# A change to a kernel

A Trainium2 kernel in raw Bass. Each change is traced through the code before it is run; then its result is given, and at the end why.

## The inputs

The reference program's inputs, by name, type and shape:

~~~text
x: float32 [8, 512, 256]
ctx_1024: float32 [8, 1024, 256]
mask_BxSxS2_bk0: bool [8, 512, 1024]
L0_xattn_w_q: float32 [256, 256]
L0_xattn_w_k: float32 [256, 256]
L0_xattn_w_v: float32 [256, 256]
L0_xattn_w_o: float32 [256, 256]
L0_ffn_w_router: float32 [256]
L0_ffn_W_qkv: float32 [768, 256]
L0_ffn_W_out: float32 [256, 256]
L0_ffn_g1: float32 [256]
L0_ffn_g2: float32 [256]
L0_ffn_W1: float32 [682, 256]
L0_ffn_W2: float32 [682, 256]
L0_ffn_W3: float32 [256, 682]
~~~

## The kernel

This version passes the check below. Parts that the changes do not touch are left out, as marked.

~~~python
from contextlib import ExitStack
import concourse.bass as bass
from concourse import mybir
P = 128
B = 8
S = 512
SK = 1024
D = 256
H = 16
HD = D // H
HV = HD + 1
KC = D // P
QT = S // P
KT = SK // P
WORDS = SK // 4
M2 = 2
H8 = H // M2
G = 4
HG = H // G
STEPS = G * KT
N_PAIR = 3
CAP = 128
DFF = 682
FT = 6
BIG = 2.0 ** 30
DEN_LOW, DEN_HIGH = 2.0 ** -60, 2.0 ** 60
LN_EPS = 1e-5
RMS_EPS = 1e-6
F32 = mybir.dt.float32
BF16 = mybir.dt.bfloat16
U8 = mybir.dt.uint8
I32 = mybir.dt.int32
ALU = mybir.AluOpType
ACT = mybir.ActivationFunctionType
AX = mybir.AxisListType
MISC = 7
BANK_FIRST = {"xT0": 0, "xT1": 1, "K00": 2, "K01": 4, "Q0": 5, "valid": MISC}
BANK_LAST = {"wo": 0, "rows": 0, "spread": 4, "rank0": 4, "rank1": 4, "rank2": 4, "rank3": 4, "gather": 0, "hidT": 7, "k,q": 0, "v": 7, "pv": 7, "wout": 0,
             "hid2T": 1, "flag": 6, "u0": 7, "w0": 0, "u1": 1, "w1": 2, "down": 3}
FS_STEP = 17
PE_SLOT = [("P", "K00:1", 0, False), ("F", "wo0", 1, False), ("F", "wo1", 2, False), ("P", "V0", 3, True),
# ... lines 42 to 45 left out
           ("F", "pv", 20, False), ("P", "V3", 21, False), ("F", "wout", 22, False), ("P", "K10", 23, False), ("F", "hid2T", 24, False),
           ("F", "u0", 25, False), ("F", "w0", 26, False), ("F", "u1", 27, False), ("F", "w1", 28, False),
           ("F", "down:0", 29, False), ("F", "down:1", 30, False), ("X", "K00:0", 31, False)]
ACT_SLOT = [("P", "K00", 0), ("P", "K11", 5), ("F", "spread", 6), ("P", "xT0", 7), ("P", "xT1", 8), ("F", "hidT", 14),
            ("F", "v", FS_STEP), ("F", "fs", FS_STEP), ("P", "K01", 19), ("P", "differ", 21), ("P", "K10", 23), ("F", "hid2T", 24),
            ("F", "u0", 25), ("F", "u1", 27)]
DVE_ORDER = [("A", "norm3"), ("F", "wo0"), ("F", "wo1"), ("P", "V0"), ("F", "y"), ("P", "stats"), ("P", "xn"), ("F", "order0"),
             ("F", "order1"), ("N", "norm0"), ("F", "order2"), ("F", "order3"), ("P", "Q0"), ("P", "V1"), ("F", "selected"), ("P", "Q1"),
             ("F", "base"), ("F", "q"), ("N", "norm1a"), ("F", "k"), ("N", "norm1b"), ("P", "V2"), ("F", "pv"), ("P", "V3"), ("F", "wout"),
             ("N", "norm2"), ("F", "u0"), ("F", "w0"), ("F", "u1"), ("F", "w1"), ("F", "down")]
PE_SLOT_0 = [("I", "V0", 0, False), ("I", "V1", 1, False), ("I", "K10", 2, False),
             ("I", "V2", 3, False), ("I", "K11", 4, False), ("I", "V3", 5, False), ("I", "Q1", 6, False), ("P", "K00:0", 8, False),
# ... lines 58 to 67 left out
POOL_ORDER = [("F", "var"), ("P", "var"), ("F", "scatter"), ("F", "rms0"), ("F", "causal"), ("F", "rms1"), ("P", "differ"), ("F", "add")]
PE_FFN = ["wo", "spread", "gather", "hidT", "k,q", "v", "fs", "pv", "wout", "hid2T", "flag", "u0", "u1", "w0",
          "w1", "down:0", "down:1"]
ACT_FFN = ["rows", "hidT", "v", "fs", "hid2T", "u0", "u1"]
DVE_FFN = ["wo", "score", "rank0", "rank1", "rank2", "rank3", "gather", "check all", "k,q", "last base", "pv", "wout", "check", "u0", "u1", "w0", "w1",
           "down"]
POOL_FFN = ["root", "rms0", "causal", "rms1", "add"]
SPARE = { "spread": 13, "gather": 14, "hidT": 10, "pv": 14, "wout": 6, "hid2T": 10}
SPARE_FIRST = 18
SPARE_Q0 = 2
PE_FFN_MAX = ["wo0", "wo1", "spread", "gather", "hidT", "kq", "v", "sc0", "sc1", "sc2", "sc3", "pT0", "pT1", "pT2", "pT3",
              "pv", "wout", "hid2T", "u0", "w0", "u1", "w1", "down"]
ACT_FFN_MAX = ["spread", "hidT", "v", "exp0", "exp1", "pT0", "pT1", "pT2", "pT3", "hid2T", "u0", "u1"]
DVE_FFN_MAX = ["wo0", "wo1", "y", "rank0", "rank1", "rank2", "rank3", "gather", "base", "kq", "sc0", "sc1", "soft0", "sc2", "sc3", "soft1",
               "pv", "wout", "u0", "w0", "u1", "w1", "down"]
POOL_FFN_MAX = ["var", "rms0", "rms1", "add"]
def program(nc, io, out):
    with ExitStack() as top:
        sb = lambda name, shape, dt=F32: top.enter_context(nc.sbuf_tensor(name, shape, dt))
        sem = lambda name: top.enter_context(nc.semaphore(name))
        pair_bank = [top.enter_context(nc.psum_tensor(f"pair_bank{i}", [P, 2, 512], F32)) for i in range(N_PAIR)]
        o_bank = top.enter_context(nc.psum_tensor("o_bank", [P, 512], F32))
        m_bank = top.enter_context(nc.psum_tensor("m_bank", [P, 512], F32))
        bank = [pair_bank[i // 2][:, i % 2] for i in range(2 * N_PAIR)] + [o_bank[:], m_bank[:]]
# ... lines 92 to 94 left out
        before = sb("before", [P, QT, S], BF16)
        block_of = sb("block_of", [P, H8])
        parity = sb("parity", [P, 2])
        causal = sb("causal", [P, CAP])
        neg_half = sb("neg_half", [P, QT])
        wq, wk, wv = (sb(n, [P, KC, D]) for n in ("wq_sb", "wk_sb", "wv_sb"))
        wo = sb("wo", [P, KC, D])
        wqkv = sb("wqkv", [P, KC, 3 * D])
        wout = sb("wout", [P, KC, D])
        w1, w2 = (sb(n, [P, KC, FT * P]) for n in ("w1", "w2"))
        w3 = sb("w3", [P, FT, D])
        wr_b, g1_b, g2_b = (sb(n, [P, D]) for n in ("wr_b", "g1_b", "g2_b"))
        valid = sb("valid", [P, B, KT])
        all_valid = sb("all_valid", [P, KT])
        ctx_in = sb("ctx_in", [P, KC, SK])
        x_in = sb("x_in", [P, QT, D])
        mask_in = sb("mask_in", [P, QT, SK], U8)
        mask_words = mask_in[:].rearrange("p t k -> p (t k)").bitcast(I32)
        k_sb = [sb(f"k_sb{i}", [P, M2, SK]) for i in range(2)]
# ... lines 114 to 119 left out
        xn = sb("xn", [P, QT, D])
        xn_t = sb("xn_t", [P, KC, S])
        o_blk = sb("o_blk", [P, S])
        o_nrm = sb("o_nrm", [P, S])
        o_t = sb("o_t", [P, KC, S])
        inv_all = sb("inv_all", [P, B * G, S // 32])
        x1 = sb("x1", [P, QT, D])
# ... lines 127 to 141 left out
        in_order = nc.dram_tensor("in_order", [CAP, D + 1], F32, kind="Internal").ap()
# ... lines 143 to 145 left out
        hid = sb("hid", [P, D])
        hid_t = sb("hid_t", [P, KC, CAP])
        hid2_t = sb("hid2_t", [P, KC, CAP])
        k_f = sb("k_f", [P, M2, CAP])
        q_f = sb("q_f", [P, M2, 2, CAP])
        v_s = sb("v_s", [P, H * HV + 16])
        p_f = sb("p_f", [P, HG, M2, 2, CAP])
        p_head = lambda h: p_f[:, h % H8 // 2, h // H8, h % 2]
        inv_f = sb("inv_f", [P, B, S // 32])
        f_nrm = sb("f_nrm", [P, KC, QT, 32])
        os_t = sb("os_t", [P, KC, CAP])
        att = sb("att", [P, D])
        half_tanh = [sb(f"half_tanh{r}", [P, 3 * P]) for r in range(2)]
        silu2 = [sb(f"silu2{r}", [P, 3 * P]) for r in range(2)]
        gate = sb("gate", [P, FT, P])
        differs = sb("differs", [P, B])
        checks = sb("checks", [P, 3])
        flags = sb("flags", [1, 3])
        flags_i = sb("flags_i", [1, 1], I32)
        w_in = {n: sem(f"{n}_in") for n in ("wk", "wv", "wq", "ffn_w", "rows", "ctx_half")}
        before_set, spare_done = sem("before_set"), sem("spare_done")
        consts, w_zero, w_perm, valid_ready, valid_t = (
            sem("consts"), sem("w_zero"), sem("w_perm"), sem("valid_ready"), sem("valid_t"))
        ctx_ready, ctx_free, x_ready, x_free = sem("ctx_ready"), sem("ctx_free"), sem("x_ready"), sem("x_free")
        mask_ready, mask_free, differ_ready = sem("mask_ready"), sem("mask_free"), sem("differ_ready")
        var_ready, rstd_ready, xn_ready, xT_sb = sem("var_ready"), sem("rstd_ready"), sem("xn_ready"), sem("xT_sb")
        k_sb_ready, v_sb_ready, q_sb_ready = sem("k_sb_ready"), sem("v_sb_ready"), sem("q_sb_ready")
        bank_free = [sem(f"bank_free{i}") for i in range(8)]
        done = {n: sem(f"{n}_done") for n in (
            "K", "V", "xT", "Q", "wo", "spread", "gather", "hidT", "kq", "v", "sc", "pT", "pv", "wout", "hid2T", "u",
            "w", "down", "flag")}
        s_ready, s_free = [sem(f"s_ready{i}") for i in range(N_PAIR)], [sem(f"s_free{i}") for i in range(N_PAIR)]
        o_ready, o_free, o_t_ready = sem("o_ready"), sem("o_free"), sem("o_t_ready")
        xres_in, x1_free = sem("xres_in"), sem("x1_free")
        var2_ready, rstd2_ready = sem("var2_ready"), sem("rstd2_ready")
        score_ready, all_ready, sel_ready, added, add_done = (
            sem("score_ready"), sem("all_ready"), sem("sel_ready"), sem("added"), sem("add_done"))
        rows_read, rows_copied = sem("rows_read"), sem("rows_copied")
        place_ready, rows_placed, xtok_in = sem("place_ready"), sem("rows_placed"), sem("xtok_in")
        ms_ready, rms_ready, hid_ready, hidT_sb = sem("ms_ready"), sem("rms_ready"), sem("hid_ready"), sem("hidT_sb")
        v_s_ready, kq_sb, pf_ready, pf_causal = sem("v_s_ready"), sem("kq_sb"), sem("pf_ready"), sem("pf_causal")
        os_ready, hid2_ready, hid2T_sb = sem("os_ready"), sem("hid2_ready"), sem("hid2T_sb")
        tanh_ready, tanh_free, gate_ready, delta_ready = (
            sem("tanh_ready"), sem("tanh_free"), sem("gate_ready"), sem("delta_ready"))
        base_ready, base_stored, checks_ready = sem("base_ready"), sem("base_stored"), sem("checks_ready")
        by_head = lambda t: t[:, 0:H * HV].rearrange("p (h c) -> p h c", c=HV)
        def load_ctx(sp, b):
            sp.wait_ge(ctx_free, 2)
            sp.sem_inc(ctx_free, -2)
            sp.dma_start(ctx_in[:], io["ctxT"][b].rearrange("(c p) k -> p c k", p=P)).then_inc(ctx_ready, 16)
        def load_x(sp, b):
            sp.wait_ge(x_free, 1)
            sp.sem_inc(x_free, -1)
            sp.dma_start(x_in[:], io["x"][b].rearrange("(t p) d -> p t d", p=P)).then_inc(x_ready, 16)
        def load_residual(sp, b):
            sp.wait_ge(x1_free, 1)
            sp.sem_inc(x1_free, -1)
            sp.dma_start(x1[:], io["x"][b].rearrange("(t p) d -> p t d", p=P)).then_inc(xres_in, 16)
        def load_mask(sp, b):
            sp.wait_ge(mask_free, 1)
            sp.sem_inc(mask_free, -1)
            sp.dma_start(mask_in[:], io["mask"][b].rearrange("(t p) k -> p t k", p=P)).then_inc(mask_ready, 16)
        def store(sp, b):
            sp.wait_ge(base_ready, 1)
            sp.sem_inc(base_ready, -1)
            sp.dma_start(out[b].rearrange("(t p) d -> p t d", p=P), base[:]).then_inc(base_stored, 16)
        def load_selected(sp, n):
            sp.wait_ge(rows_placed, 16 * QT * (n + 1))
            sp.dma_start(x_tok[:], in_order[:]).then_inc(xtok_in, 16)
        def transposes(dst, srcs):
            for n, src in enumerate(srcs):
                last = nc.tensor.transpose(dst[:, n * P:(n + 1) * P], src, ident[:])
            return last
        strips = [slice(j, j + 32) for j in range(0, P, 32)]
        def product(dst, pairs, begins=True, ends=True):
            for n, (a, c) in enumerate(pairs):
                for j in strips:
                    last = nc.tensor.matmul(dst[j], a[:, j], c, start=(begins and n == 0),
                                            stop=(ends and n == len(pairs) - 1))
            return last
        def share(part, n):
            return range(n) if part is None else range(part * n // 2, (part + 1) * n // 2)
        def spare_products(n, dst):
            for k in range(n):
                last = nc.tensor.matmul(dst, before[:, 0, 0:P], before[:, 1], start=True, stop=True)
            return last
        def take_bank(pe, i):
            pe.wait_ge(bank_free[i], 1)
            pe.sem_inc(bank_free[i], -1)
            return bank[i]
        def pe_project(pe, stage, i, part=None):
# ... lines 237 to 271 left out
        def pe_ffn(pe, stage, i, part=None):
# ... lines 273 to 306 left out
            elif stage == "hidT":
                pe.wait_ge(hid_ready, 1)
                pe.sem_inc(hid_ready, -1)
                dst = take_bank(pe, i)
                transposes(dst, [hid[:, c * P:(c + 1) * P] for c in range(KC)]).then_inc(done["hidT"], 1)
            elif stage in ("q", "k"):
                if stage == "q":
# ... lines 314 to 338 left out
            elif stage == "v":
                dst = take_bank(pe, i)
                product(dst[:, 0:D], [(hid_t[:, c], wqkv[:, c, 2 * D:3 * D]) for c in range(KC)]).then_inc(done["v"], 1)
            elif stage == "pv":
                pe.wait_ge(pf_causal, 1)
# ... lines 344 to 359 left out
            elif stage == "hid2T":
                pe.wait_ge(hid2_ready, 1)
                pe.sem_inc(hid2_ready, -1)
                dst = take_bank(pe, i)
                transposes(dst, [x_res[:, c * P:(c + 1) * P] for c in range(KC)]).then_inc(done["hid2T"], 1)
            elif stage in ("u0", "u1", "w0", "w1"):
                r = int(stage[1])
                if stage == "u0":
                    pe.wait_ge(hid2T_sb, 1)
                    pe.sem_inc(hid2T_sb, -1)
                w = w1 if stage[0] == "u" else w2
                dst = take_bank(pe, i)
                for f in range(3):
                    last = product(dst[:, f * P:(f + 1) * P],
                                   [(w[:, c, (3 * r + f) * P:(3 * r + f + 1) * P], hid2_t[:, c]) for c in range(KC)])
                last.then_inc(done[stage[0]], 1)
            elif stage == "down":
                pe.wait_ge(gate_ready, 2 if part is None else 1)
                pe.sem_inc(gate_ready, -2 if part is None else -1)
                dst = bank[i] if part == 1 else take_bank(pe, i)
                last = product(dst[:, 0:D], [(gate[:, f], w3[:, f]) for f in share(part, FT)], part != 1, part != 0)
                if part != 0:
                    last.then_inc(done["down"], 1)
            elif stage == "flag":
                pe.wait_ge(o_free, 1)
# ... lines 385 to 387 left out
        def key_tile(b, s, r):
            m, t = s // KT // 2, s % KT
            return k_sb[b % 2][32 * r:32 * r + 32, m, t * P:(t + 1) * P]
        def query_tile(b, s, r):
            m, par = s // KT // 2, s // KT % 2
            return q_sb[b % 2][32 * r:32 * r + 32, m, par, :]
        def ring(b, s, e, after=0):
            n = STEPS * b + s + max(b - 1, 0) + (b > 0 and s > FS_STEP) + after
            return (2 * n + e) % N_PAIR
        def pe_ffn_scores(pe, b, s):
# ... lines 398 to 444 left out
        def act_scores(act, b, s):
            for e in range(2):
                p = ring(b, s, e)
                act.wait_ge(s_ready[p], 1)
                act.sem_inc(s_ready[p], -1)
                nc.scalar.activation(probs[s % 2][:, 2 * e:2 * e + 2, :], pair_bank[p][:], ACT.Exp, scale=HD ** -0.5
                                     ).then_inc(s_free[p], 1)
# ... lines 452 to 472 left out
        def act_ffn(act, stage, i):
# ... lines 474 to 501 left out
            elif stage in ("u0", "u1"):
                r = int(stage[1])
                act.wait_ge(done["u"], 1)
                act.sem_inc(done["u"], -1)
                act.wait_ge(tanh_free, 1)
                act.sem_inc(tanh_free, -1)
                nc.scalar.activation(half_tanh[r][:], bank[i][:, 0:3 * P], ACT.Tanh, scale=0.5).then_inc(tanh_ready, 1)
        def act_ffn_scores(act, b, s):
            for e in range(2):
                p = ring(b, s, e, 1)
                act.wait_ge(s_ready[p], 1)
                act.sem_inc(s_ready[p], -1)
                nc.scalar.activation(p_f[:, 2 * e:2 * e + 2].rearrange("p r m a k -> p r (m a k)"), pair_bank[p][:], ACT.Exp,
                                     scale=HD ** -0.5).then_inc(s_free[p], 1)
                act.drain().then_inc(pf_ready, 1)
# ... lines 517 to 534 left out
        def dve_project(dve, stage, b, i, ok, general=False):
# ... lines 536 to 571 left out
            elif stage[0] == "Q":
                m = int(stage[1])
                dve.wait_ge(done["Q"], 1)
                dve.sem_inc(done["Q"], -1)
                nc.vector.tensor_scalar(q_sb[b % 2][:, m, 0], bank[i], parity[:, 0:1], None, ALU.mult).then_inc(q_sb_ready, 1)
                nc.vector.tensor_scalar(q_sb[b % 2][:, m, 1], bank[i], parity[:, 1:2], None, ALU.mult).then_inc(bank_free[i], 1)
                dve.drain().then_inc(q_sb_ready, 1)
        def square_sum(dve, src, col):
            nc.vector.scalar_tensor_tensor(out=squares[:], in0=src, scalar=1.0, in1=src, op0=ALU.mult, op1=ALU.mult,
                                           accum_out=ms[:, col:col + 1])
            dve.drain().then_inc(ms_ready, 1)
        def select(t):
            return nc.vector.tensor_scalar(sel[:, t], iota_r[:], rank[:, t, 0:1], rank[:, t, 1:2], ALU.subtract, ALU.is_equal)
        def select_tile(t):
            select(t).then_inc(sel_ready, 1)
        def put(t):
            nc.vector.tensor_tensor(place[t][:], rank[:, t, 0:1], rank[:, t, 1:2], ALU.add).then_inc(place_ready, 1)
        def dve_ffn(dve, stage, b, i):
            if stage == "wo":
# ... lines 591 to 597 left out
                dve.drain()
                nc.vector.tensor_scalar(veps2[:], mv2[:, :, 1], LN_EPS, None, ALU.add).then_inc(var2_ready, 1)
                for t in range(QT):
                    last = nc.vector.tensor_scalar(y[:, t], bank[i + t][:, 0:D], mv2[:, t, 0:1], None, ALU.subtract)
# ... lines 602 to 612 left out
            elif stage in ("wo0", "wo1"):
# ... lines 614 to 619 left out
                nc.vector.tensor_tensor(x1[:, 2 * pr:2 * pr + 2], x1[:, 2 * pr:2 * pr + 2],
                                        bank[i].rearrange("p (t d) -> p t d", t=2), ALU.add).then_inc(bank_free[i], 1)
                dve.drain()
                for t in (2 * pr, 2 * pr + 1):
# ... lines 624 to 666 left out
            elif stage in ("gather", "selected"):
# ... lines 668 to 683 left out
                nc.vector.scalar_tensor_tensor(out=hid[:], in0=x_sel, scalar=ms[:, 0:1], in1=g1_b[:],
                                               op0=ALU.mult, op1=ALU.mult).then_inc(hid_ready, 1)
            elif stage in ("base", "last base"):
                if stage == "last base":
# ... lines 688 to 723 left out
            elif stage == "pv":
# ... lines 725 to 732 left out
                for par in range(2):
                    nc.vector.tensor_tensor(f_nrm[:, :, :, par * HD:(par + 1) * HD], sums[:, :, par, :, 0:HD],
                                            inv[:, :, par].unsqueeze(3).broadcast_to([P, M2, QT, HD]), ALU.mult)
                dve.drain()
                nc.vector.transpose(os_t[:].rearrange("p m k -> p (m k)"), f_nrm[:].rearrange("p m c r -> p (m c r)")
                                    ).then_inc(os_ready, 1)
            elif stage == "wout":
                dve.wait_ge(done["wout"], 1)
                dve.sem_inc(done["wout"], -1)
                nc.vector.tensor_tensor(x_res[:], x_sel, bank[i][:, 0:D], ALU.add)
                dve.drain()
                square_sum(dve, x_res[:], 2)
                nc.vector.tensor_copy(att[:], bank[i][:, 0:D]).then_inc(bank_free[i], 1)
                dve.wait_ge(rms_ready, 1)
                dve.sem_inc(rms_ready, -1)
                nc.vector.scalar_tensor_tensor(out=x_res[:], in0=x_res[:], scalar=ms[:, 2:3], in1=g2_b[:],
                                               op0=ALU.mult, op1=ALU.mult).then_inc(hid2_ready, 1)
            elif stage in ("u0", "u1"):
                r = int(stage[1])
                dve.wait_ge(tanh_ready, 1)
                dve.sem_inc(tanh_ready, -1)
                nc.vector.scalar_tensor_tensor(out=silu2[r][:], in0=half_tanh[r][:], scalar=1.0, in1=bank[i][:, 0:3 * P],
                                               op0=ALU.add, op1=ALU.mult).then_inc(bank_free[i], 1)
                dve.drain().then_inc(tanh_free, 1)
            elif stage in ("w0", "w1"):
                r = int(stage[1])
                dve.wait_ge(done["w"], 1)
                dve.sem_inc(done["w"], -1)
                nc.vector.scalar_tensor_tensor(out=gate[:, 3 * r:3 * r + 3].rearrange("p f k -> p (f k)"), in0=bank[i][:, 0:3 * P],
                                               scalar=0.5, in1=silu2[r][:], op0=ALU.mult, op1=ALU.mult
                                               ).then_inc(bank_free[i], 1)
                dve.drain().then_inc(gate_ready, 1)
            elif stage == "check all":
                nc.vector.tensor_scalar(ties[0][:], inv_all[:].rearrange("p n c -> p (n c)"), DEN_LOW, None, ALU.is_ge)
                dve.drain()
                nc.vector.scalar_tensor_tensor(out=ties[0][:], in0=inv_all[:].rearrange("p n c -> p (n c)"), scalar=DEN_HIGH,
                                               in1=ties[0][:], op0=ALU.is_le, op1=ALU.mult, accum_out=checks[:, 0:1])
                dve.wait_ge(mask_free, 1)
                nc.vector.tensor_reduce(checks[:, 1:2], differs[:], op=ALU.add, axis=AX.X)
            elif stage == "check":
                nc.vector.tensor_scalar(ties[0][:, 0:B * S // 32], inv_f[:].rearrange("p b c -> p (b c)"), DEN_LOW, None,
                                        ALU.is_ge)
                dve.drain()
                nc.vector.scalar_tensor_tensor(out=ties[0][:, 0:B * S // 32], in0=inv_f[:].rearrange("p b c -> p (b c)"),
                                               scalar=DEN_HIGH, in1=ties[0][:, 0:B * S // 32], op0=ALU.is_le, op1=ALU.mult,
                                               accum_out=checks[:, 2:3])
                dve.drain().then_inc(checks_ready, 1)
            elif stage == "down":
                dve.wait_ge(done["down"], 1)
                dve.sem_inc(done["down"], -1)
                nc.vector.tensor_tensor(att[:], att[:], bank[i][:, 0:D], ALU.add).then_inc(bank_free[i], 1)
                dve.drain().then_inc(delta_ready, 1)
        def pool_project(pool, stage):
            if stage == "var":
                pool.wait_ge(var_ready, 1)
                pool.sem_inc(var_ready, -1)
                nc.gpsimd.tensor_scalar(veps[:], mv[:, :, 1], LN_EPS, None, ALU.add)
                pool.drain()
                nc.gpsimd.tensor_tensor(rstd[:], veps[:], neg_half[:], ALU.pow).then_inc(rstd_ready, 1)
            elif stage == "differ":
                pool.wait_ge(mask_ready, 32)
                pool.sem_inc(mask_ready, -32)
                first = mask_row[:].bitcast(I32)
                for t in range(QT):
                    last = nc.gpsimd.tensor_tensor(mask_words[:, t * WORDS:(t + 1) * WORDS], mask_words[:, t * WORDS:(t + 1) * WORDS],
                                                   first, ALU.subtract)
                last.then_inc(differ_ready, 1)
        def pool_ffn(pool, stage, n=None):
# ... lines 801 to 824 left out
            elif stage == "add":
                pool.wait_ge(base_stored, 16)
                pool.sem_inc(base_stored, -16)
                pool.wait_ge(delta_ready, 1)
                pool.sem_inc(delta_ready, -1)
                nc.gpsimd.indirect_dma_start(out.rearrange("b s d -> (b s) d"), bass.IndirectOffsetOnAxis(row_of[:, 0:1], 0),
                                             att[:], None, compute_op=ALU.add).then_inc(added, 16)
                if n != B - 1:
                    pool.wait_ge(added, 16 * (n + 1))
# ... lines 834 to 842 left out
        def slots(b, table):
            has = {"A": b > 0, "F": b > 0, "N": True, "P": b < B - 1, "X": b < B - 2, "I": True}
            return [e[1:] + (e[0],) for e in table if has[e[0]]]
        with ExitStack() as ctx:
            own = lambda name, shape, dt=F32: ctx.enter_context(nc.sbuf_tensor(name, shape, dt))
# ... lines 848 to 853 left out
            def _(sp):
                def load_mask_and_row(b):
                    load_mask(sp, b)
                    sp.dma_start(mask_row[:], io["mask"][b, 0].partition_broadcast(P)).then_inc(mask_ready, 16)
                load_x(sp, 0)
                for w, n, s in ((w_perm_in[0], "wkT", "wk"), (w_perm_in[1], "wqT", "wq")):
                    sp.dma_start(w, io[n].rearrange("(c p) n -> p c n", p=P)).then_inc(w_in[s], 16)
                sp.wait_ge(ctx_free, 2)
                sp.sem_inc(ctx_free, -2)
                for e, ready in enumerate((ctx_ready, w_in["ctx_half"])):
                    keys = slice(e * 512, (e + 1) * 512)
                    sp.dma_start(ctx_in[:, :, keys], io["ctxT"][0].rearrange("(c p) k -> p c k", p=P)[:, :, keys]
                                 ).then_inc(ready, 16)
                sp.dma_start(wv[:], io["wvT"].rearrange("(c p) n -> p c n", p=P)).then_inc(w_in["wv"], 16)
                for b in range(B):
                    sp.dma_start(rows_u8[b * KT:(b + 1) * KT], io["mask"][b, 0].rearrange("(t p) -> t p", p=P)
                                 ).then_inc(w_in["rows"], 16)
                load_residual(sp, 0)
                load_x(sp, 1)
                load_mask_and_row(0)
                load_ctx(sp, 1)
                sp.wait_ge(w_zero, 1)
                sp.sem_inc(w_zero, -1)
                sp.dma_start(wo[:], io["woT"].rearrange("(c p) n -> p c n", p=P)).then_inc(w_in["ffn_w"], 16)
                sp.dma_start(wqkv[:], io["wqkvT"].rearrange("(c p) n -> p c n", p=P)).then_inc(w_in["ffn_w"], 16)
                sp.dma_start(wout[:], io["woutT"].rearrange("(c p) n -> p c n", p=P)).then_inc(w_in["ffn_w"], 16)
                sp.dma_start(w1[:, :, 0:DFF], io["w1T"].rearrange("(c p) n -> p c n", p=P)).then_inc(w_in["ffn_w"], 16)
                sp.dma_start(w2[:, :, 0:DFF], io["w2T"].rearrange("(c p) n -> p c n", p=P)).then_inc(w_in["ffn_w"], 16)
                full = DFF // P
                sp.dma_start(w3[:, 0:full], io["w3T"][0:full * P].rearrange("(c p) n -> p c n", p=P)
                             ).then_inc(w_in["ffn_w"], 16)
                sp.dma_start(w3[0:DFF - full * P, full], io["w3T"][full * P:DFF]).then_inc(w_in["ffn_w"], 16)
                for dst, name in ((wr_b, "w_router"), (g1_b, "g1"), (g2_b, "g2")):
                    sp.dma_start(dst[:], io[name].partition_broadcast(P)).then_inc(w_in["ffn_w"], 16)
                for b in range(B):
                    if b + 2 < B:
                        load_x(sp, b + 2)
                    if b > 0:
                        load_selected(sp, b - 1)
                        load_residual(sp, b)
                        store(sp, b - 1)
                    if b + 1 < B:
                        load_mask_and_row(b + 1)
                    if b + 2 < B:
                        load_ctx(sp, b + 2)
                store(sp, B - 1)
            N_FFN_W = 10
            @block.gpsimd
            def _(pool):
                nc.gpsimd.memset(before[:], 1.0).then_inc(before_set, 1)
                nc.gpsimd.memset(ident[:], 0.0)
                nc.gpsimd.memset(neg_half[:], -0.5)
                nc.gpsimd.memset(causal[:], 0.0)
                nc.gpsimd.memset(block_of[:], 1.0)
                nc.gpsimd.memset(ones_col[:], 1.0)
                nc.gpsimd.memset(all_valid[:], 1.0)
                nc.gpsimd.memset(va[0][:, :, H * HV:], 1.0)
                pool.drain()
                nc.gpsimd.affine_select(out=ident[:], in_=ident[:], compare_op=ALU.not_equal, fill=1.0, base=0,
                                        pattern=[[-1, P]], channel_multiplier=1)
                nc.gpsimd.affine_select(out=block_of[:], in_=block_of[:], compare_op=ALU.is_ge, fill=0.0,
                                        base=0, pattern=[[-HD, H8]], channel_multiplier=1)
                pool.drain()
                nc.gpsimd.affine_select(out=block_of[:], in_=block_of[:], compare_op=ALU.is_gt, fill=0.0,
                                        base=HD, pattern=[[HD, H8]], channel_multiplier=-1)
                pool.drain().then_inc(consts, 1)
                pool_project(pool, "var")
                nc.gpsimd.memset(w1[:, :, DFF:], 0.0)
                nc.gpsimd.memset(w2[:, :, DFF:], 0.0)
                nc.gpsimd.memset(w3[:, DFF // P], 0.0)
                pool.drain().then_inc(w_zero, 1)
                nc.gpsimd.memset(va[1][:, :, H * HV:], 1.0)
                nc.gpsimd.memset(v_s[:], 1.0)
                nc.gpsimd.iota(y_tok[:, :, D], pattern=[[P, QT]], base=0, channel_multiplier=1,
                               allow_small_or_imprecise_dtypes=True)
                nc.gpsimd.iota(iota_r[:], pattern=[[1, CAP]], base=0, channel_multiplier=0,
                               allow_small_or_imprecise_dtypes=True)
                pool.wait_ge(spare_done, 1)
                for t in range(QT):
                    nc.gpsimd.affine_select(out=before[:, t], in_=before[:, t], compare_op=ALU.is_gt, fill=0.0,
                                            base=t * P, pattern=[[-1, S]], channel_multiplier=1)
                nc.gpsimd.affine_select(out=causal[:], in_=causal[:], compare_op=ALU.is_ge, fill=-1e30,
                                        base=0, pattern=[[-1, CAP]], channel_multiplier=1)
                pool.drain().then_inc(consts, 1)
                pool_project(pool, "differ")
                for b in range(B):
                    for stage, kind in slots(b, POOL_ORDER):
                        if kind == "F":
                            pool_ffn(pool, stage, b - 1)
                        else:
                            pool_project(pool, stage)
                for stage in POOL_FFN:
                    pool_ffn(pool, stage, B - 1)
            @block.scalar
            def _(act):
                for n, (w, s) in enumerate(((wk, "wk"), (wq, "wq"))):
                    act.wait_ge(w_in[s], 16)
                    for c in range(KC):
                        nc.scalar.activation(w[:, c].rearrange("p (m h d) -> p m h d", m=M2, h=H8),
                                             w_perm_in[n][:, c].rearrange("p (m d h) -> p m h d", m=M2, h=H8), ACT.Copy)
                    act.drain().then_inc(w_perm, 1)
                for stage in ("K00", "xT0", "xT1", "K01"):
                    act_project(act, stage, 0, BANK_FIRST[stage])
                for b in range(B):
                    todo = slots(b, ACT_SLOT if b > 0 else ACT_SLOT_0)
                    for s in range(STEPS):
                        act_scores(act, b, s)
                        for stage, at, kind in todo:
                            if at == s and kind in ("P", "I", "X"):
                                act_project(act, stage, b if stage == "differ" else b + {"I": 0, "P": 1, "X": 2}[kind], MISC)
                            elif at == s and stage == "fs":
                                act_ffn_scores(act, b, s)
                            elif at == s:
                                act_ffn(act, stage, MISC)
                act_project(act, "differ", B - 1, MISC)
                for stage in ACT_FFN:
                    if stage == "fs":
                        act_ffn_scores(act, B - 1, STEPS - 1)
                    else:
                        act_ffn(act, stage, BANK_LAST[stage])
            @block.vector
            def _(dve):
                for s in bank_free:
                    dve.sem_inc(s, 1)
                for s in s_free:
                    dve.sem_inc(s, 1)
                for s in (x_free, mask_free, o_free, x1_free):
                    dve.sem_inc(s, 1)
                dve.sem_inc(ctx_free, 2)
                dve.sem_inc(tanh_free, 2)
                dve.sem_inc(add_done, 1)
                nc.vector.memset(first_row[:], 0.0)
                dve_project(dve, "stats", 0, MISC, None)
                dve.wait_ge(consts, 1)
                nc.vector.tensor_reduce(parity[:], block_of[:].rearrange("p (h a) -> p a h", a=2), op=ALU.add, axis=AX.X)
                dve_project(dve, "xn", 0, MISC, None)
                dve.wait_ge(w_in["rows"], 16 * B)
                nc.vector.tensor_scalar(rows[:], rows_u8[:], -1.0, 1.0, ALU.mult, ALU.add).then_inc(valid_ready, 1)
                dve.wait_ge(valid_t, 1)
                nc.vector.tensor_copy(valid[:].rearrange("p b t -> p (b t)"), bank[BANK_FIRST["valid"]][:, 0:B * KT]
                                      ).then_inc(bank_free[BANK_FIRST["valid"]], 1)
                dve_project(dve, "Q0", 0, BANK_FIRST["Q0"], None)
                dve.drain()
                for b in range(B):
                    if b == 1:
                        dve.wait_ge(consts, 2)
                        dve.wait_ge(w_in["ffn_w"], 16 * N_FFN_W)
                    for stage, kind in slots(b, DVE_ORDER if b > 0 else DVE_ORDER_0):
                        dve.drain()
                        if kind == "A":
                            dve_norm(dve, b - 1, int(stage[4]))
                        elif kind == "N":
                            dve_norm(dve, b, int(stage[4]), stage[5:])
                        elif kind in ("P", "I"):
                            dve_project(dve, stage, b + (kind == "P"), MISC, valid[:, b + (kind == "P")])
                        else:
                            dve_ffn(dve, stage, b - 1, MISC)
                dve.drain()
                dve_norm(dve, B - 1, G - 1)
                dve.drain()
                for stage in DVE_FFN:
                    dve_ffn(dve, stage, B - 1, BANK_LAST.get(stage, MISC))
                    dve.drain()
                dve.wait_ge(done["flag"], 1)
                dve.sem_inc(done["flag"], -1)
                nc.vector.tensor_scalar(flags[0:1, 0:1], bank[BANK_LAST["flag"]][0:1, 0:1], float(P * B * G * S // 32), None,
                                        ALU.not_equal)
                nc.vector.tensor_scalar(flags[0:1, 1:2], bank[BANK_LAST["flag"]][0:1, 1:2], 0.0, None, ALU.is_gt)
                nc.vector.tensor_scalar(flags[0:1, 2:3], bank[BANK_LAST["flag"]][0:1, 2:3], float(P * B * S // 32), None,
                                        ALU.not_equal)
                dve.drain()
                nc.vector.tensor_reduce(flags_i[:], flags[:], op=ALU.max, axis=AX.X)
                dve.drain()
            @block.tensor
            def _(pe):
                def stage_part(name):
                    return name.split(":")[0], MISC, int(name.split(":")[1]) if ":" in name else None
                def valid_keys():
                    pe.wait_ge(valid_ready, 1)
                    pe.sem_inc(valid_ready, -1)
                    dst = take_bank(pe, BANK_FIRST["valid"])
                    nc.tensor.transpose(dst[:, 0:B * KT], rows[:], ident[0:B * KT, 0:B * KT]).then_inc(valid_t, 1)
# ... lines 1036 to 1041 left out
                pe_project(pe, "xT1", BANK_FIRST["xT1"])
                pe.wait_ge(w_in["ctx_half"], 16)
                pe_project(pe, "K01", BANK_FIRST["K01"], 0)
                valid_keys()
# ... lines 1046 to 1048 left out
                spare_products(SPARE_Q0, o_bank[:]).then_inc(spare_done, 1)
                pe.wait_ge(w_in["wv"], 16)
                for i in range(4):
                    pe.wait_ge(bank_free[i], 1)
                for b in range(B):
                    todo = slots(b, PE_SLOT if b > 0 else PE_SLOT_0)
                    if b == 1:
                        pe.wait_ge(w_in["ffn_w"], 16 * N_FFN_W)
                    for s in range(STEPS):
                        if b == 0 and s == 1:
# ... lines 1059 to 1090 left out
        with ExitStack() as ctx:
            own = lambda name, shape, dt=F32: ctx.enter_context(nc.sbuf_tensor(name, shape, dt))
# ... lines 1093 to 1099 left out
            gsem = lambda name: top.enter_context(nc.semaphore(name))
# ... lines 1101 to 1170 left out
            def _(sp):
                general = sp.value_load(flags_i[0:1, 0:1], min_val=0, max_val=1)
                sp.wait_ge(added, 16 * B)
                with sp.If(general == 1):
                    with sp.Fori(0, B) as b:
                        load_x(sp, b)
                        load_ctx(sp, b)
                        load_mask(sp, b)
                        load_residual(sp, b)
                        store(sp, b)
                    sp.wait_ge(added, 32 * B)
            @block.gpsimd
            def _(pool):
                general = pool.value_load(flags_i[0:1, 0:1], min_val=0, max_val=1)
                with pool.If(general == 1):
                    pool.wait_ge(added, 16 * B)
                    pool.sem_inc(add_done, 1)
                    for b in range(B):
                        pool_project(pool, "var")
                        for stage in POOL_FFN_MAX:
                            pool_ffn(pool, stage, B + b)
            @block.scalar
            def _(act):
                general = act.value_load(flags_i[0:1, 0:1], min_val=0, max_val=1)
                with act.If(general == 1):
                    with act.Fori(0, B) as b:
                        for stage in ("K00", "K01", "K10", "K11", "xT0", "xT1"):
                            act_project(act, stage, 0, MISC)
                        for s in range(STEPS):
                            for e in range(2):
                                act.wait_ge(g_ready[e], 1)
                                act.sem_inc(g_ready[e], -1)
                                nc.scalar.activation(probs[s % 2][:, 2 * e:2 * e + 2, :], pair_bank[e][:], ACT.Exp,
                                                     scale=HD ** -0.5).then_inc(g_read[e], 1)
                        for stage in ACT_FFN_MAX:
                            if stage[0:2] in ("ex", "pT"):
                                act_ffn_max(act, stage, MISC)
                            else:
                                act_ffn(act, stage, MISC)
            @block.vector
            def _(dve):
                general = dve.value_load(flags_i[0:1, 0:1], min_val=0, max_val=1)
                with dve.If(general == 1):
                    nc.vector.tensor_scalar(lower[:], ident[:], -BIG, None, ALU.mult)
                    nc.vector.memset(neg_rows, 0.0)
                    nc.vector.memset(first_row[:], 0.0)
                    dve.drain().then_inc(lower_set, 1)
                    for i in range(2):
                        dve.sem_inc(g_read[i], 1)
                        dve.sem_inc(m_read[i], 1)
                    with dve.Fori(0, B) as b:
                        dve_project(dve, "stats", 0, MISC, None)
                        dve.wait_ge(mask_ready, 16)
                        dve.sem_inc(mask_ready, -16)
                        nc.vector.tensor_copy(mask_bf, mask_in[:])
                        dve.drain().then_inc(mask_free, 1)
                        nc.vector.tensor_reduce(masked[:], mask_bf, op=ALU.add, axis=AX.X)
                        dve.drain()
                        nc.vector.tensor_scalar(has_key[:], masked[:], float(SK), None, ALU.is_lt)
                        dve.drain()
                        for t in range(QT):
                            nc.vector.tensor_scalar(mask_fix[:, t], mask_bf[:, t], has_key[:, t:t + 1], None, ALU.mult)
                        dve.drain().then_inc(fix_ready, 1)
                        dve_project(dve, "xn", 0, MISC, None, general=True)
                        for stage in ("V0", "V1", "V2", "V3", "Q0", "Q1"):
                            dve_project(dve, stage, 0, MISC, all_valid[:])
                        for n in range(H):
                            for t in range(QT):
                                i = t % 2
                                dve.wait_ge(m_ready[i], 1)
                                dve.sem_inc(m_ready[i], -1)
                                nc.vector.tensor_reduce(neg_max[:, t, n:n + 1], pair_bank[i][:], op=ALU.max, axis=AX.XY,
                                                        negate=True).then_inc(m_read[i], 1)
                        dve.drain().then_inc(neg_ready, 1)
                        dve.wait_ge(negT_ready, 1)
                        dve.sem_inc(negT_ready, -1)
                        nc.vector.tensor_copy(neg_rows[0:H, :], bank[MISC][0:H, :]).then_inc(bank_free[MISC], 1)
                        dve.drain().then_inc(neg_rows_set, 1)
                        for g in range(G):
                            dve.drain()
                            dve_norm(dve, 0, g)
                        for stage in DVE_FFN_MAX:
                            dve.drain()
                            if stage[0:2] in ("kq", "sc", "so"):
                                dve_ffn_max(dve, stage, MISC)
                            else:
                                dve_ffn(dve, stage, 0, MISC)
                        dve.drain()
# ... lines 1259 to 1326 left out
def kernel(**inputs):
# ... lines 1328 to 1333 left out
    def head_minor(w):
        return c(w.reshape(M2, H8, HD, D).transpose(0, 2, 1, 3).reshape(D, D).T)
# ... lines 1336 to 1353 left out
    io = {n: nc.dram_tensor(f"in_{n}", v.shape, mybir.dt.from_np(v.dtype), kind="ExternalInput").ap()
          for n, v in arrays.items()}
    out = nc.dram_tensor("out_dram", (B, S, D), mybir.dt.float32, kind="ExternalOutput").ap()
# ... lines 1357 to 1360 left out
~~~

## The check

Each version is built for the chip and then run in the instruction-level simulator with its race detector on. The run must end, and the outputs must be finite and agree with the reference within bounds. A version can fail by a data race, a semaphore race, a deadlock, NaN or inf, wrong values, a read of memory that it has not written, or a refusal by the build. The simulator fills memory that was never written with NaN and refuses most reads of bytes that still belong to an earlier tile. The race detector takes semaphore waits and drains, with what follows from them, as order. Queue order serves between TensorE's matmuls and transposes, except in the row-tile case below; on another engine it does not order a compute instruction's write after an earlier compute instruction's read, whatever the distance. It also counts as data races, when nothing orders them, two engines on one PSUM bank and 32-partition quadrant, reads included; two matmuls from different row tiles of one tiling mode into one bank and quadrant; and two Pool instructions in which different Q7 cores both read or both write the same 16 partitions, the cores being counted from each operand's start partition. A wait on an engine's compute instruction covers its earlier compute instructions. Most reads of SBUF or PSUM bytes last written under another tensor's name are refused, padding included.

## Change 1, to the kernel above

~~~diff
--- before.py
+++ after.py
@@ -22,6 +22,8 @@
 CAP = 128
 DFF = 682
 FT = 6
+REST = DFF - (FT - 1) * P
+W2_REST = 64
 BIG = 2.0 ** 30
 DEN_LOW, DEN_HIGH = 2.0 ** -60, 2.0 ** 60
 LN_EPS = 1e-5
@@ -101,7 +103,7 @@
         wo = sb("wo", [P, KC, D])
         wqkv = sb("wqkv", [P, KC, 3 * D])
         wout = sb("wout", [P, KC, D])
-        w1, w2 = (sb(n, [P, KC, FT * P]) for n in ("w1", "w2"))
+        w1, w2 = sb("w1", [P, KC, FT * P]), sb("w2", [P, KC, (FT - 1) * P])
         w3 = sb("w3", [P, FT, D])
         wr_b, g1_b, g2_b = (sb(n, [P, D]) for n in ("wr_b", "g1_b", "g2_b"))
         valid = sb("valid", [P, B, KT])
@@ -157,6 +159,7 @@
         att = sb("att", [P, D])
         half_tanh = [sb(f"half_tanh{r}", [P, 3 * P]) for r in range(2)]
         silu2 = [sb(f"silu2{r}", [P, 3 * P]) for r in range(2)]
+        u_w = sb("u_w", [REST, P])
         gate = sb("gate", [P, FT, P])
         differs = sb("differs", [P, B])
         checks = sb("checks", [P, 3])
@@ -185,8 +188,8 @@
         ms_ready, rms_ready, hid_ready, hidT_sb = sem("ms_ready"), sem("rms_ready"), sem("hid_ready"), sem("hidT_sb")
         v_s_ready, kq_sb, pf_ready, pf_causal = sem("v_s_ready"), sem("kq_sb"), sem("pf_ready"), sem("pf_causal")
         os_ready, hid2_ready, hid2T_sb = sem("os_ready"), sem("hid2_ready"), sem("hid2T_sb")
-        tanh_ready, tanh_free, gate_ready, delta_ready = (
-            sem("tanh_ready"), sem("tanh_free"), sem("gate_ready"), sem("delta_ready"))
+        rest_done, tanh_ready, tanh_free, gate_ready, delta_ready = (
+            sem("rest_done"), sem("tanh_ready"), sem("tanh_free"), sem("gate_ready"), sem("delta_ready"))
         base_ready, base_stored, checks_ready = sem("base_ready"), sem("base_stored"), sem("checks_ready")
         by_head = lambda t: t[:, 0:H * HV].rearrange("p (h c) -> p h c", c=HV)
         def load_ctx(sp, b):
@@ -369,9 +372,11 @@
                     pe.sem_inc(hid2T_sb, -1)
                 w = w1 if stage[0] == "u" else w2
                 dst = take_bank(pe, i)
-                for f in range(3):
+                for f in {"u1": (2, 0, 1), "w1": (0, 1)}.get(stage, (0, 1, 2)):
                     last = product(dst[:, f * P:(f + 1) * P],
                                    [(w[:, c, (3 * r + f) * P:(3 * r + f + 1) * P], hid2_t[:, c]) for c in range(KC)])
+                    if stage == "u1" and f == 2:
+                        last.then_inc(rest_done, 1)
                 last.then_inc(done[stage[0]], 1)
             elif stage == "down":
                 pe.wait_ge(gate_ready, 2 if part is None else 1)
@@ -748,18 +753,29 @@
                 nc.vector.scalar_tensor_tensor(out=x_res[:], in0=x_res[:], scalar=ms[:, 2:3], in1=g2_b[:],
                                                op0=ALU.mult, op1=ALU.mult).then_inc(hid2_ready, 1)
             elif stage in ("u0", "u1"):
-                r = int(stage[1])
+                r, n = int(stage[1]), 3 - int(stage[1])
+                if r == 1:
+                    rest = bank[i][:, 2 * P:3 * P]
+                    dve.wait_ge(rest_done, 1)
+                    dve.sem_inc(rest_done, -1)
+                    nc.vector.scalar_tensor_tensor(out=u_w[:], in0=rest[W2_REST:W2_REST + REST], scalar=0.5, in1=rest[0:REST],
+                                                   op0=ALU.mult, op1=ALU.mult)
                 dve.wait_ge(tanh_ready, 1)
                 dve.sem_inc(tanh_ready, -1)
-                nc.vector.scalar_tensor_tensor(out=silu2[r][:], in0=half_tanh[r][:], scalar=1.0, in1=bank[i][:, 0:3 * P],
-                                               op0=ALU.add, op1=ALU.mult).then_inc(bank_free[i], 1)
+                nc.vector.scalar_tensor_tensor(out=silu2[r][:, 0:n * P], in0=half_tanh[r][:, 0:n * P], scalar=1.0,
+                                               in1=bank[i][:, 0:n * P], op0=ALU.add, op1=ALU.mult).then_inc(bank_free[i], 1)
+                if r == 1:
+                    nc.vector.scalar_tensor_tensor(out=gate[0:REST, FT - 1], in0=half_tanh[r][0:REST, 2 * P:3 * P], scalar=1.0,
+                                                   in1=u_w[:], op0=ALU.add, op1=ALU.mult)
                 dve.drain().then_inc(tanh_free, 1)
             elif stage in ("w0", "w1"):
                 r = int(stage[1])
                 dve.wait_ge(done["w"], 1)
                 dve.sem_inc(done["w"], -1)
-                nc.vector.scalar_tensor_tensor(out=gate[:, 3 * r:3 * r + 3].rearrange("p f k -> p (f k)"), in0=bank[i][:, 0:3 * P],
-                                               scalar=0.5, in1=silu2[r][:], op0=ALU.mult, op1=ALU.mult
+                n = 3 - r
+                nc.vector.scalar_tensor_tensor(out=gate[:, 3 * r:3 * r + n].rearrange("p f k -> p (f k)"),
+                                               in0=bank[i][:, 0:n * P], scalar=0.5, in1=silu2[r][:, 0:n * P],
+                                               op0=ALU.mult, op1=ALU.mult
                                                ).then_inc(bank_free[i], 1)
                 dve.drain().then_inc(gate_ready, 1)
             elif stage == "check all":
@@ -878,7 +894,10 @@
                 sp.dma_start(wqkv[:], io["wqkvT"].rearrange("(c p) n -> p c n", p=P)).then_inc(w_in["ffn_w"], 16)
                 sp.dma_start(wout[:], io["woutT"].rearrange("(c p) n -> p c n", p=P)).then_inc(w_in["ffn_w"], 16)
                 sp.dma_start(w1[:, :, 0:DFF], io["w1T"].rearrange("(c p) n -> p c n", p=P)).then_inc(w_in["ffn_w"], 16)
-                sp.dma_start(w2[:, :, 0:DFF], io["w2T"].rearrange("(c p) n -> p c n", p=P)).then_inc(w_in["ffn_w"], 16)
+                w2_in = io["w2T"].rearrange("(c p) n -> p c n", p=P)
+                whole = (FT - 1) * P
+                sp.dma_start(w2[:], w2_in[:, :, 0:whole]).then_inc(w_in["ffn_w"], 16)
+                sp.dma_start(w1[:, :, whole + W2_REST:whole + W2_REST + REST], w2_in[:, :, whole:DFF]).then_inc(w_in["ffn_w"], 16)
                 full = DFF // P
                 sp.dma_start(w3[:, 0:full], io["w3T"][0:full * P].rearrange("(c p) n -> p c n", p=P)
                              ).then_inc(w_in["ffn_w"], 16)
@@ -897,7 +916,7 @@
                     if b + 2 < B:
                         load_ctx(sp, b + 2)
                 store(sp, B - 1)
-            N_FFN_W = 10
+            N_FFN_W = 11
             @block.gpsimd
             def _(pool):
                 nc.gpsimd.memset(before[:], 1.0).then_inc(before_set, 1)
@@ -919,7 +938,7 @@
                 pool.drain().then_inc(consts, 1)
                 pool_project(pool, "var")
                 nc.gpsimd.memset(w1[:, :, DFF:], 0.0)
-                nc.gpsimd.memset(w2[:, :, DFF:], 0.0)
+                nc.gpsimd.memset(gate[:, FT - 1], 0.0)
                 nc.gpsimd.memset(w3[:, DFF // P], 0.0)
                 pool.drain().then_inc(w_zero, 1)
                 nc.gpsimd.memset(va[1][:, :, H * HV:], 1.0)
~~~

### Trace

1. The hunks in order.
   - Constants: `REST = 682 - 640 = 42`, `W2_REST = 64`.
   - `w2` shrinks to `[P, 2, 640]`; `w1` stays `[P, 2, 768]`.
   - New SBUF buffer `u_w`, `[42, 128]` F32.
   - New semaphore `rest_done`.
   - PE stages: "u1" runs f in the order 2, 0, 1 and increments `rest_done` after f=2; "w1" runs f = 0, 1 only.
   - DVE "u1": waits `rest_done`, forms `u_w` from two partition ranges of `bank[i]` columns 256:384, then writes `silu2[1][:, 0:256]` and `gate[0:42, 5]`. DVE "w1" covers `gate[:, 3:5]`.
   - SP: the w2 load is split in two, the rest going to `w1[:, :, 704:746]`; `N_FFN_W` becomes 11.
   - Pool: the w2 memset is replaced by one on `gate[:, 5]`.

2. Sizes. `w2` loses 2*128*4 = 1024 bytes per partition and `u_w` adds 512, so space goes down. One semaphore is added. The full semaphore total cannot be formed, since some declarations are left out, but the growth is one.

3. Weights. Does any column of `w1` stay unwritten or get overwritten? Pool's `memset(w1[:, :, DFF:], 0.0)` covers 682..767 and is drained into `w_zero`. SP waits `w_zero` before it loads 0..681 and 704..745. The two loads are disjoint, and 682..703 and 746..767 stay zero. `w2[:]` receives all 640 columns. This closes on the `w_zero` wait.

4. Load count. The increments on `w_in["ffn_w"]` come from wo, wqkv, wout, w1, w2, the w2 rest, the two w3 parts, and wr_b, g1_b, g2_b: 11 in all. PE and DVE wait for 16*11 = 176 at b == 1, which only all eleven together reach.

5. Zero rows of `gate`. PE's "down" reads `gate[:, 5]` on all 128 partitions, but DVE writes only 0..41. Rows 42..127 come from Pool's memset, which precedes `w_zero`, then SP's loads, then the 176 waits in PE and DVE. `w3[:, 5]` is zero from row 42 on as well. No NaN enters, and the memset is ordered before DVE's first write of `gate[0:42, 5]`.

6. Arithmetic. For f=2 the stationary columns are `w1[:, c, 640:768]`. Output partitions 0..41 hold u's rest, and 64..105 hold w's rest. `u_w` is intended to be 0.5*w*u, and `(tanh + 1) * u_w` matches the other tiles' formula. For r=1, n=2, so `gate[:, 3:5]` gets tiles 3 and 4 and tile 5 comes from the new instruction. `share(1, 6)` = 3..5 is read after w1's `gate_ready`, and DVE writes tile 5 in the earlier stage u1, before that drain. The ordering to PE holds.

7. Accumulation flags in u1. f=2 completes both c products in all four strips before f=0 starts. The `start` of f=0 clears bits over bank × quadrant but not data, by the Trainium skill's PSUM page. Columns 256:384 need no further accumulation, so they keep their values.

8. PSUM access in u1. What orders DVE's new read against PE? PE issues f=2 (8 matmuls), the last with `last.then_inc(rest_done, 1)`, then f=0 (8) and f=1 (8) into columns 0:128 and 128:256 of the same `dst`. Each f writes all four quadrants through `dst[j]`. DVE does `dve.wait_ge(rest_done, 1)` and then reads `rest[64:106]` and `rest[0:42]`, which is quadrants 2, 3 and 0, 1 of that bank. `rest_done` covers PE only through f=2.
   Is there a later wait before the read? The wait on `tanh_ready` stands after the `u_w` instruction. The stage before it in `DVE_ORDER` is w0, whose wait on `done["w"]` covers PE only up to w0, which precedes u1 (slots 26, 27). In the tail, `DVE_FFN` runs u0 and then u1; u0's waits likewise cannot cover matmuls of u1. So 16 PE writes are unordered with a DVE read in the same bank and quadrants. Disjoint columns do not help: the PSUM page says to guard by bank × quadrant, and the check counts this as a data race.

9. The same read against ScalarE. ACT waits `done["u"]` and reads `bank[i][:, 0:384]` for the tanh. DVE's `u_w` read, held only by `rest_done`, may still be running at that time. Reads against reads count too, so this is a second unordered pair. Before the change, DVE touched the bank only after `tanh_ready`.

10. `u_w` on DVE. It is written by the first instruction and read as `in1` of the `gate[0:REST, FT - 1]` instruction. Between them stand the wait on ACT's `tanh_ready` and the silu2 instruction, but no drain. ACT's increment follows from PE's `done["u"]` and not from DVE's write, so it does not cover that write. The intervening instruction may hide staleness on silicon, but under the detector's rule only waits and drains order; this read after write is a further race.

11. Operand legality. The `u_w` instruction takes both tensor inputs from PSUM. The PSUM page says that a VectorE instruction may take at most one such input, and that with two the chip reads the second as zeros with no error reported. On silicon that would make tile 5 of `gate` zero. Whether the builder refuses it is not stated; the page describes silent behaviour, so a refusal cannot be derived from the printed lines. Different start partitions (64 and 0) matter for SBUF inputs in the hang rule, and neither input is SBUF.

12. Semaphore use. `rest_done` gets +1 and -1 per u1 pass. In the steady loop, the next u1 in PE comes only after that batch's earlier stages, which depend on DVE, so it stays at 0 or 1. The `bank_free[i]` increment on the silu2 instruction follows the `u_w` read on the same queue, so the release covers it. No deadlock: f=2 needs nothing from DVE beyond the bank.

13. Weighing. The PE/DVE conflict on the u1 bank holds on every schedule, as no increment orders f=0 and f=1 with the DVE read. The ACT/DVE read pair and the undrained `u_w` point the same way. The two-PSUM operand is a second fault, which would come first only if the build checks it; otherwise it would show as wrong values, after the race. The forecast is a data race, first at batch 1's u1 stage.

Verdict before the run: it fails with a data race (chance of passing: 3 in 100).

### Result

The version was refused by the build.

~~~text
AssertionError: scalar_tensor_tensor: in0 and in1 cannot both be in PSUM; an instruction reads at most one non-scalar input from PSUM (copy one to SBUF first)
  line 1376, in kernel: program(nc, io, out)
  line 993, in program: @block.vector
  line 1029, in _: dve_ffn(dve, stage, b - 1, MISC)
  line 761, in dve_ffn: nc.vector.scalar_tensor_tensor(out=u_w[:], in0=rest[W2_REST:W2_REST + REST], scalar=0.5, in1=rest[0:REST],
~~~

## Trying a fix

Step 11 found it: line 761 gives `rest[64:106]` as `in0` and `rest[0:42]` as `in1`, both PSUM, and the build refuses. Copy one into `u_w` first. The races of steps 8 to 10 need the reads after `tanh_ready`, and drains around `u_w`.

~~~diff
--- before.py
+++ after.py
@@ -759,11 +759,15 @@
                     dve.wait_ge(rest_done, 1)
                     dve.sem_inc(rest_done, -1)
-                    nc.vector.scalar_tensor_tensor(out=u_w[:], in0=rest[W2_REST:W2_REST + REST], scalar=0.5, in1=rest[0:REST],
-                                                   op0=ALU.mult, op1=ALU.mult)
                 dve.wait_ge(tanh_ready, 1)
                 dve.sem_inc(tanh_ready, -1)
+                if r == 1:
+                    nc.vector.tensor_copy(u_w[:], rest[W2_REST:W2_REST + REST])
+                    dve.drain()
+                    nc.vector.scalar_tensor_tensor(out=u_w[:], in0=u_w[:], scalar=0.5, in1=rest[0:REST],
+                                                   op0=ALU.mult, op1=ALU.mult)
                 nc.vector.scalar_tensor_tensor(out=silu2[r][:, 0:n * P], in0=half_tanh[r][:, 0:n * P], scalar=1.0,
                                                in1=bank[i][:, 0:n * P], op0=ALU.add, op1=ALU.mult).then_inc(bank_free[i], 1)
                 if r == 1:
+                    dve.drain()
                     nc.vector.scalar_tensor_tensor(out=gate[0:REST, FT - 1], in0=half_tanh[r][0:REST, 2 * P:3 * P], scalar=1.0,
                                                    in1=u_w[:], op0=ALU.add, op1=ALU.mult)
~~~

Each instruction now has at most one PSUM input. `tanh_ready` follows `done["u"]` and the tanh read, so neither PE nor ACT touches the bank during the DVE reads; drains order each use of `u_w`, and `bank_free` still comes after the last PSUM read. No buffer or semaphore is added. The remaining risks are the copy of 42 partitions from start 64 to start 0 and the extra semaphore against left-out declarations. A pass is likely. Chance of passing: 85 in 100.

The patched version passed the check.

The run confirms that one PSUM input per instruction, the reads after `tanh_ready` and the drains around `u_w` together pass; no run tested these separately, and the patched version was not run on a chip. It cures the fault and gives up the early `u_w` product, meant to overlap PE's f=0 and f=1 and the tanh. The `rest_done` wait is now redundant, since `tanh_ready` follows `done["u"]`; the semaphore could go, together with its increment in PE.

## Why change 1 failed

A VectorE instruction may take at most one tensor input from PSUM, by the Trainium skill's page "PSUM — Partial Sum Buffer", and the build enforces it; two partition ranges of one bank are still two PSUM inputs. The build fails before any access is ordered or raced.

Before the change, the `scalar_tensor_tensor` calls of the u and w stages paired the bank with `half_tanh` or `silu2` in SBUF, which kept them within the rule.

The trace in hindsight. Step 11 found the operand pair and the rule, then held that "a refusal cannot be derived from the printed lines" because the page describes silent behaviour, and left open whether the builder checks it. Step 13 rightly said that this fault would come first if the build checks it, but forecast the race instead, and so the verdict names the wrong failure.

The races of steps 8 to 10 are likely real by the check's rules, but were not run: the refusal hid them, and the patched version has none of them. The counts of steps 4 (11 loads, 176) and 8 (8 matmuls per f, 16 left) are right.

To carry over. When a change gives a VectorE instruction two non-scalar tensor inputs, resolve both to their memory; if both are PSUM views, whether in one bank or in two and on whatever partitions, forecast the build refusal before any race, except for the `MATCH_VALUE_LOAD` + `FIND_INDEX_8` and `MATCH_VALUE_LOAD` + `MATCH_REPLACE_8` pairs, whose inputs do not count by the PSUM page.
